# A change to a kernel

A Trainium2 kernel in raw Bass. Each change is traced through the code before it is run; then its result is given, and at the end why.

## The inputs

From the reference program:

~~~python
kernel_name = 'mk_metaformer_d4_conv_nchw256_r4_5ba5d0'
~~~

The reference program's inputs, by name, type and shape:

~~~text
x: float32 [8, 64, 16, 16]
L0_conv_qkv_w: float32 [192, 64, 1, 1]
L0_conv_qkv_b: float32 [192]
L0_conv_dw3_w: float32 [192, 1, 3, 3]
L0_conv_dw3_b: float32 [192]
L0_conv_pw3_w: float32 [192, 24, 1, 1]
L0_conv_pw3_b: float32 [192]
L0_conv_dw5_w: float32 [192, 1, 5, 5]
L0_conv_dw5_b: float32 [192]
L0_conv_pw5_w: float32 [192, 24, 1, 1]
L0_conv_pw5_b: float32 [192]
L0_conv_proj_w: float32 [64, 192, 1, 1]
L0_conv_proj_b: float32 [64]
L0_ffn_gate_w: float32 [64, 8]
L0_ffn_gate_b: float32 [8]
L0_ffn_W1: float32 [8, 64, 128]
L0_ffn_b1: float32 [8, 128]
L0_ffn_W2: float32 [8, 128, 64]
L0_ffn_b2: float32 [8, 64]
L1_conv_w1: float32 [64, 64, 3, 3]
L1_conv_b1: float32 [64]
L1_conv_w2: float32 [72, 64, 3, 3]
L1_conv_b2: float32 [72]
L1_conv_wd: float32 [64, 64, 3, 3]
L1_ffn_attention_mask: float32 [8, 1, 1, 1024]
L1_ffn_wr: float32 [64, 1]
L1_ffn_br: float32 [1]
L1_ffn_w1: float32 [64, 256]
L1_ffn_b1: float32 [256]
L1_ffn_w2: float32 [256, 64]
L1_ffn_b2: float32 [64]
L2_conv_weight: float32 [256, 64]
L2_conv_bias: float32 [256]
L2_ffn_Wr: float32 [64, 8]
L2_ffn_br: float32 [8]
L2_ffn_W1: float32 [8, 64, 64]
L2_ffn_b1: float32 [8, 64]
L2_ffn_g1: float32 [8, 64]
L2_ffn_be1: float32 [8, 64]
L2_ffn_m1: float32 [8, 64]
L2_ffn_v1: float32 [8, 64]
L2_ffn_W2: float32 [8, 64, 64]
L2_ffn_b2: float32 [8, 64]
L2_ffn_g2: float32 [8, 64]
L2_ffn_be2: float32 [8, 64]
L2_ffn_m2: float32 [8, 64]
L2_ffn_v2: float32 [8, 64]
L2_ffn_Wo: float32 [8, 64, 64]
L2_ffn_bo: float32 [8, 64]
L3_conv_w_in: float32 [64, 1, 3, 3]
L3_conv_b_in: float32 [64]
L3_conv_w_red: float32 [16, 64]
L3_conv_b_red: float32 [16]
L3_conv_w_span: float32 [9, 16]
L3_conv_b_span: float32 [9]
L3_conv_w_out: float32 [64, 1, 3, 3]
L3_conv_b_out: float32 [64]
L3_ffn_gate_w: float32 [64, 8]
L3_ffn_gate_b: float32 [8]
L3_ffn_w1: float32 [8, 64, 256]
L3_ffn_b1: float32 [8, 256]
L3_ffn_w2: float32 [8, 256, 64]
L3_ffn_b2: float32 [8, 64]
~~~

## The kernel

This version passes the check below. Parts that the changes do not touch are left out, as marked.

~~~python
from contextlib import ExitStack
import concourse.bass as bass
import numpy as np
from concourse import mybir
ALU = mybir.AluOpType
ACT = mybir.ActivationFunctionType
F32 = mybir.dt.float32
BF16 = mybir.dt.bfloat16
FP16 = mybir.dt.float16
I32 = mybir.dt.int32
AX = mybir.AxisListType
P = 128
B, C, H, W = 8, 64, 16, 16
NB = B // 2
PIX = H * W
COLS = NB * PIX
HC = COLS // 2
TILES = B * PIX // P
PITCH, PW = H + 2, W + 4
PROWS = 2 + NB * PITCH
AROWS = (NB - 1) * PITCH + H
E = 8
HD = 8
SCALES = 3
SAMPLES = 36
CG = 16
FH0, FH1, FH3 = 128, 256, 256
CAP = -(-5 * B * PIX // (4 * E))
TOPK = PIX // 2 - 1
GSCALE = 4096.0
BIG = 1.0e30
SECTIONS = [
    [("center", P), ("mean32", 32), ("spread", 4 * P), ("ident", P), ("ones", P), ("before", E * E), ("epsc", 1), ("epst", 1), ("epsa", 1), ("epsb", 1)],
    [("wq3", 3 * P), ("bq3", 3), ("wkv", 2 * P), ("bkv", SCALES * 2 * P), ("dw5", 75), ("db5", 3), ("dw3", 27), ("db3", 3),
     ("pwq", 6 * P), ("bqq", 3), ("pwkv", 12 * P), ("proj", 3 * P), ("bproj", 1), ("vkmask", P), ("headmask", 32), ("headspread", 4 * P)],
    [("gate0", 2 * E), ("gb0", E), ("w1_0", E * 2 * FH0), ("b1_0", E), ("w2_0", E * C), ("b2_0", C),
     ("sel24", E)],
    [("c1w", 9 * P), ("c1b", 1), ("c2w", 9 * 144), ("c2b", 72), ("pos", 2 * 72),
     ("qidx", 2), ("wd", 5 * C)],
    [("wr1", 2), ("br1", 1), ("before1", 2 * PIX), ("w1_1", 2 * FH1), ("b1_1", 2), ("w2_1", 2 * C), ("b2_1", 1)],
    [("ssw", 4 * P), ("ssb", 4)],
    [("wr2", E), ("br2", E), ("w1_2", E * P), ("w2_2", E * P), ("wo_2", E * P), ("bn1", 5 * E),
     ("bn2", 5 * E), ("bo2", P)],
    [("dwi", 9), ("dbi", 1), ("red", 32), ("bred", 1), ("span", 9 * P), ("dwo", 9), ("dbo", 1)],
    [("gate3", 2 * E), ("gb3", E), ("tri", P), ("w1_3", E * FH3), ("b1_3", E * 2), ("w2_3", E * 2 * C), ("b2_3", C)],
]
AT = {}
WIDTH = []
for _n, _s in enumerate(SECTIONS):
    _at = 0
    for _name, _cols in _s:
# ... lines 52 to 58 stand in the diff
        def sem(name):
            return ctx.enter_context(nc.semaphore(name))
        X = sb("X", [P, COLS])
        Y = sb("Y", [P, COLS])
        SQ = sb("SQ", [P, COLS])
        SD = sb("SD", [P, COLS])
        wconst = sb("wconst", [P, WIDTH[0]])
        wbuf = [sb(f"wbuf{i}", [P, max(w for n, w in enumerate(WIDTH) if n and n % 2 == i)]) for i in range(2)]
        wsb = [wconst if n == 0 else wbuf[n % 2] for n in range(len(SECTIONS))]
        PS = ctx.enter_context(nc.psum_tensor("PS", [P, 8 * 512], F32))
        def bank(n, cols=512):
            return PS[:, n * 512:n * 512 + cols]
        def wt(name, a=0, n=None, p0=0, p1=P):
            s, at, cols = AT[name]
            n = cols - a if n is None else n
            return wsb[s][p0:p1, at + a:at + a + n]
        x_in = sem("x_in")
        w_in = [sem(f"w_in{n}") for n in range(len(SECTIONS))]
        stored = sem("stored")
        ln_centered, ln_squared, ln_var, ln_sd, ln_rstd, ln_spread, ln_placed, ln_done = (sem(n) for n in (
            "ln_centered", "ln_squared", "ln_var", "ln_sd", "ln_rstd", "ln_spread", "ln_placed", "ln_done"))
        dve_step = sem("dve_step")
        act_step = sem("act_step")
        pool_step = sem("pool_step")
        steps = {"dve": 0, "act": 0, "pool": 0}
        def load_weights(sp, n):
            sp.dma_start(wsb[n][:, 0:WIDTH[n]], packs[n]).then_inc(w_in[n], 16)
        def after(eng, ins):
            steps["dve"] += 1
            ins.then_inc(dve_step, 1)
            eng.wait_ge(dve_step, steps["dve"])
        def after_act(eng, ins):
            steps["act"] += 1
            ins.then_inc(act_step, 1)
            eng.wait_ge(act_step, steps["act"])
        def after_pool(eng, ins):
            steps["pool"] += 1
            ins.then_inc(pool_step, 1)
            eng.wait_ge(pool_step, steps["pool"])
        def ln_pe(pe, n):
# ... lines 99 to 106 left out
            for h in range(2):
                pe.wait_ge(ln_rstd, 2 * n + h + 1)
                for q in range(4):
                    mm = pe.matmul(bank(2 + h)[:, q * P:(q + 1) * P], wt("spread", q * P, P), SD[:, h * P:(h + 1) * P],
# ... lines 111 to 153 left out
        with ExitStack() as sctx, nc.Block() as block:
            QKVP = [sb(f"QKVP{j}", [P, PROWS, PW], F32, sctx) for j in range(3)]
# ... lines 156 to 161 left out
            KSUM = sb("KSUM", [P, SCALES, NB, 32], F32, sctx)
# ... lines 163 to 166 left out
            padded, diag, ones_set, qkv_in, kv_ps, kv_biased, kv_ready, dw3_ps, d3_ready, d5_ready = (sem(n) for n in (
                "padded", "diag", "ones_set", "qkv_in", "kv_ps", "kv_biased", "kv_ready", "dw3_ps", "d3_ready", "d5_ready"))
            qkv_ps, q_ps, q_ready, vk_ps, vk_ready, den_ps, den_out, den_inv, num_ps, num_out, inv_ps, att_ready, proj_ps = (
                sem(n) for n in ("qkv_ps", "q_ps", "q_ready", "vk_ps", "vk_ready", "den_ps", "den_out", "den_inv", "num_ps",
                                 "num_out", "inv_ps", "att_ready", "proj_ps"))
            tap_ready, tap_used, d5a_ready = sem("tap_ready"), sem("tap_used"), sem("d5a_ready")
# ... lines 173 to 175 left out
            def _(sp):
                xv = x_dram.rearrange("(g b) c p -> g c b p", g=2)
                for g in range(2):
                    sp.dma_start(X[C * g:C * g + C, :].rearrange("c (b p) -> c b p", b=NB), xv[g]).then_inc(x_in, 16)
                for n in range(3):
                    load_weights(sp, n)
            @block.gpsimd
            def _(pool):
# ... lines 184 to 188 left out
                for m in range(27):
                    pool.tensor_scalar(DG[:, m, :], wt("ident"), wt("dw3", m, 1), None, ALU.mult).then_inc(diag, 1)
# ... lines 191 to 211 left out
            def _(pe):
# ... lines 213 to 223 left out
                def kv_group(s, g):
# ... lines 225 to 227 left out
                    for i in range(2):
# ... lines 229 to 233 left out
                        else:
                            for j in range(3):
                                r0 = g * PITCH + i * (H // 2)
                                src = D3[j][:, cc] if s == 1 else D5[j][:, r0:r0 + H // 2, :].rearrange("p r w -> p (r w)")
                                mm = pe.matmul(o, src, wt("pwkv", ((s - 1) * 3 + j) * 2 * P, 2 * P),
# ... lines 239 to 281 left out
                def queries(s):
                    for h in range(2):
                        if s == 2:
                            pe.wait_ge(q_ready, 3 + h)
                        for j in range(3):
                            src = D3[j][:, h * HC:(h + 1) * HC] if s == 1 else acc_images(D5[j], h)
                            mm = pe.matmul(bank(4 + h), wt("pwq", ((s - 1) * 3 + j) * P, P), src,
# ... lines 289 to 324 left out
            def _(act):
# ... lines 326 to 330 left out
                for j in range(3):
                    for h in range(2):
                        act.wait_ge(qkv_ps, 2 * j + h + 1)
                        src = bank(qbank[2 * j + h])
                        if j == 0:
                            act.activation(QR[0][:, h * HC:(h + 1) * HC], src, ACT.Relu, bias=wt("bqq", 0, 1)).then_inc(q_ready, 1)
                        act.activation(pair(QKVP[j], h, 2, 2), images(src), ACT.Identity, bias=wt("bq3", j, 1)).then_inc(qkv_in, 1)
                for j in range(3):
                    act.wait_ge(qkv_in, 2 * j + 2)
                    for i in range(GTAPS):
                        m = VTAPS + i
                        src = QKVP[j][:, m // 5:m // 5 + AROWS, m % 5:m % 5 + W]
                        if i == 0:
                            if j >= 2:
                                act.wait_ge(d5_ready, j - 1)
                            act.activation(D5B[j % 2][:, :, :], src, ACT.Identity, bias=wt("db5", j, 1), scale=wt("dw5", j * 25 + m, 1)).then_inc(tap_ready, 1)
# ... lines 347 to 350 left out
                        act.activation(TAP[n % 2][:, :, :], src, ACT.Copy, scale=wt("dw5", j * 25 + m, 1)).then_inc(tap_ready, 1)
# ... lines 352 to 364 left out
                def numerators(s):
                    for bp in range(2):
                        n = 2 * s + bp
                        act.wait_ge(num_ps, n + 1)
                        act.activation(ATT[s][:, bp * HC:(bp + 1) * HC], bank(2), ACT.Copy).then_inc(num_out, 1)
# ... lines 370 to 378 left out
            def _(dve):
# ... lines 380 to 382 left out
                def kv_bias(s):
                    for g in range(NB):
                        n = 4 * s + g
                        dve.wait_ge(kv_ps, n + 1)
                        bias = wt("bkv", s * 2 * P, 2 * P).rearrange("p (o c) -> p o c", o=1).broadcast_to([P, 2, 2 * P])
                        dve.tensor_tensor(KV[:, s, g, :, 0:2 * P], bank(n % 2).rearrange("p (t c) -> p t c", t=2), bias,
                                          ALU.add).then_inc(kv_biased, 1)
                def mask_vk(s):
                    for bp in range(2):
                        n = 2 * s + bp
                        dve.wait_ge(vk_ps, n + 1)
                        for i in range(2):
                            ps = bank(6 + n % 2)[:, i * 129:(i + 1) * 129]
                            dve.tensor_tensor(VK[:, s, 2 * bp + i, :], ps[:, 0:P], wt("vkmask"), ALU.mult)
                            ins = dve.tensor_scalar(KSUM[:, s, 2 * bp + i, :], wt("headmask"), ps[:, P:P + 1], None, ALU.mult)
                        ins.then_inc(vk_ready, 1)
# ... lines 399 to 408 left out
                def depthwise5(j):
                    for m in range(VTAPS):
                        src = QKVP[j][:, m // 5:m // 5 + AROWS, m % 5:m % 5 + W]
                        w = wt("dw5", j * 25 + m, 1)
                        if m == 0:
                            after(dve, dve.tensor_scalar(D5[j][:, :, :], src, w, None, ALU.mult))
                        else:
                            ins = dve.scalar_tensor_tensor(out=D5[j][:, :, :], in0=src, scalar=w, in1=D5[j][:, :, :],
                                                           op0=ALU.mult, op1=ALU.add)
                            if m < VTAPS - 1:
                                after(dve, ins)
                            else:
                                ins.then_inc(d5a_ready, 1)
# ... lines 422 to 441 left out
        def softmax_dve(dve, LG, RED, n, exps, k, summed):
            mx = RED[:, 0:n].rearrange("p (t o) -> p t o", o=1)
            after(dve, dve.tensor_reduce(RED[:, 0:n], LG[:, :, :], AX.X, ALU.max))
            dve.tensor_tensor(LG[:, :, :], LG[:, :, :], mx.broadcast_to([P, n, E]), ALU.subtract).then_inc(exps, 1)
# ... lines 446 to 448 left out
            after(dve, dve.tensor_tensor(LG[:, :, :], LG[:, :, :], mx.broadcast_to([P, n, E]), ALU.mult))
        def rank_dve(dve, PR, CMP, CMP2, RANK):
            shape = [P, TILES, E, E]
            ej = PR[:, :, :].rearrange("p t (o j) -> p t o j", o=1).broadcast_to(shape)
            ee = PR[:, :, :].rearrange("p t (e o) -> p t e o", o=1).broadcast_to(shape)
            low = wt("before").rearrange("p (o e j) -> p o e j", o=1, e=E).broadcast_to(shape)
            dve.tensor_tensor(CMP[:, :, :, :], ej, ee, ALU.is_gt)
            after(dve, dve.tensor_tensor(CMP2[:, :, :, :], ej, ee, ALU.is_equal))
# ... lines 457 to 459 left out
        with ExitStack() as sctx, nc.Block() as block:
            LG = sb("LG", [P, TILES, E], F32, sctx)
# ... lines 462 to 472 left out
            g_ps, g_exp, g_sum, cw_ready, cwt_ps, cwt_in, hid_ps, hid_in, bc_ps, hs_ready, hs_used, f0_ps, cast0, cwt3_ps = (
                sem(n) for n in ("g_ps", "g_exp", "g_sum", "cw_ready", "cwt_ps", "cwt_in", "hid_ps", "hid_in",
                                 "bc_ps", "hs_ready", "hs_used", "f0_ps", "cast0", "cwt3_ps"))
            CH = 4
            zeroed = sem("zeroed")
            @block.sync
            def _(sp):
                load_weights(sp, 3)
# ... lines 481 to 485 left out
            def _(pe):
# ... lines 487 to 493 left out
                for q in range(4):
                    for i in range(4):
                        t = 4 * q + i
                        mm = pe.transpose(bank(q)[0:E, i * P:(i + 1) * P], LG[:, t, :], wt("ident"))
# ... lines 498 to 534 left out
            def _(act):
# ... lines 536 to 540 left out
                for q in range(4):
                    act.wait_ge(cwt_ps, q + 1)
                    act.activation(CWT[0:E, q * HC:(q + 1) * HC], bank(q)[0:E, :], ACT.Copy).then_inc(cwt_in, 1)
                for q in range(2):
                    act.wait_ge(cwt3_ps, q + 1)
                    act.activation(CWT3[0:3 * E, q * 1024:(q + 1) * 1024], bank(4 + q).bitcast(BF16)[0:3 * E, :], ACT.Copy).then_inc(cwt_in, 1)
# ... lines 547 to 552 left out
            def _(dve):
                ln_dve(dve, 1, flat)
                dve.wait_ge(w_in[2], 16)
                sel = wt("sel24").rearrange("p (e o) -> p e o", o=1).broadcast_to([P, E, P])
                dve.tensor_copy(SELB[:, :].rearrange("p (e m) -> p e m", e=E), sel).then_inc(cast0, 1)
                dve.tensor_copy(IDB[:, :], wt("ident"))
                dve.wait_ge(g_ps, 1)
                for bh in range(2):
                    gb = wt("gb0").rearrange("p (o e) -> p o e", o=1).broadcast_to([P, 8, E])
                    raw = bank(4, TILES * E).rearrange("p (r h e) -> p h r e", h=2, e=E)
                    ins = dve.tensor_tensor(LG[:, 8 * bh:8 * bh + 8, :], raw[:, bh], gb, ALU.add)
                after(dve, ins)
                softmax_dve(dve, LG, RED, TILES, g_exp, 1, g_sum)
                rank_dve(dve, LG, CMP, CMP2, RANK)
                after(dve, dve.tensor_scalar(RANK[:, :, :], RANK[:, :, :], 2.0, None, ALU.is_lt))
                dve.tensor_tensor(LG[:, :, :], LG[:, :, :], RANK[:, :, :], ALU.mult).then_inc(cw_ready, 1)
                dve.wait_ge(cw_ready, 1)
                after(dve, dve.tensor_copy(CW3[:, :, 0, :], LG[:, :, :]))
                after(dve, dve.tensor_tensor(RANK[:, :, :], LG[:, :, :], CW3[:, :, 0, :], ALU.subtract))
                after(dve, dve.tensor_copy(CW3[:, :, 1, :], RANK[:, :, :]))
                after(dve, dve.tensor_tensor(RANK[:, :, :], RANK[:, :, :], CW3[:, :, 1, :], ALU.subtract))
                dve.tensor_copy(CW3[:, :, 2, :], RANK[:, :, :]).then_inc(cast0, 1)
                for n in range(E * CH):
                    dve.wait_ge(hid_in, n + 1)
                    dve.wait_ge(bc_ps, n + 1)
                    if n >= 4:
                        dve.wait_ge(hs_used, n - 3)
                    dve.tensor_tensor(HS[:, n % 4, :], bank(5 + n % 3), HID[:, n % 2, :], ALU.mult).then_inc(hs_ready, 1)
                for bp in range(2):
                    c = slice(bp * HC, (bp + 1) * HC)
                    dve.wait_ge(f0_ps, bp + 1)
                    dve.tensor_tensor(X[:, c], bank(bp), X[:, c], ALU.add)
        with ExitStack() as sctx, nc.Block() as block:
            VTA = sb("VTA", [P, 5, TILES * P], F32, sctx)
            front = VTA[:, :, :].rearrange("p n c -> p (n c)")
            YP = front[:, 0:PROWS * PW].rearrange("p (r w) -> p r w", w=PW)
            shifted = [front[:, PROWS * (PW + k * W):PROWS * (PW + (k + 1) * W)].rearrange("p (r w) -> p r w", w=W) for k in range(5)]
            XS, HS3 = shifted[0:2], shifted[2:5]
            GX = sb("GX", [P, 2, 2, NB, 4, P], FP16, sctx)
            PY = sb("PY", [P, TILES, 72], F32, sctx)
            BASE = sb("BASE", [P, TILES, 72], F32, sctx)
            U0 = sb("U0", [P, TILES, 72], F32, sctx)
            U1 = sb("U1", [P, TILES, 72], F32, sctx)
            WC = sb("WC", [P, SAMPLES, TILES, 4], F32, sctx)
# ... lines 597 to 616 stand in the diff
            def _(pool):
                pool.memset(YP[:, :, :], 0.0).then_inc(y_pad, 1)
                for k in range(3):
                    pool.memset(HS3[k][:, :, :], 0.0).then_inc(h_pad, 1)
                for s in range(SAMPLES):
                    pool.wait_ge(u_ready, s + 1)
                    after_pool(pool, pool.tensor_tensor(V1[:, :, :, :], U[s % 2][:, :, 0:2, :], U[s % 2][:, :, 2:4, :], ALU.add))
                    if s >= 16 and s % 8 == 0:
                        pool.wait_ge(vt_ps, 4 * (s // 8 - 1))
                    pool.tensor_tensor(VAL[:, (s // 8) % 2, :, s % 8, :], V1[:, :, 0, :], V1[:, :, 1, :], ALU.add).then_inc(val_ready, 1)
                    steps["pool"] += 0
                    pool.wait_ge(val_ready, s + 1)
            @block.tensor
            def _(pe):
                ln_pe(pe, 2)
                pe.wait_ge(w_in[3], 16)
                for h in range(2):
                    pe.wait_ge(ln_done, 5 + h)
                    for m in range(9):
                        mm = pe.matmul(bank(4 + h), wt("c1w", m * P, P), pair(YP, h, 1 + m // 3, 1 + m % 3),
                                       start=(m == 0), stop=(m == 8))
                    mm.then_inc(c1_ps, 1)
                pe.wait_ge(xs_ready, 2)
                for n in range(2 * NB):
                    bl, qh = n // 2, n % 2
                    if n >= 4:
                        pe.wait_ge(gx_done, n - 3)
                    for k in range(4):
                        r0 = bl * PITCH + 2 + qh * (H // 2) + k // 2
                        src = XS[k % 2][:, r0:r0 + H // 2, :].rearrange("p r w -> p (r w)")
                        mm = pe.transpose(bank(n % 4)[:, k * P:(k + 1) * P], src, wt("ident"))
                    mm.then_inc(gx_ps, 1)
                pe.wait_ge(h_in, 6)
                pe.wait_ge(gx_done, 2 * NB)
                for g in range(NB):
                    for i in range(2):
                        for m in range(9):
                            r0 = g * PITCH + i * (H // 2) + 1 + m // 3
                            src = HS3[m % 3][:, r0:r0 + H // 2, :].rearrange("p r w -> p (r w)")
                            mm = pe.matmul(bank(g)[:, i * 144:(i + 1) * 144], src, wt("c2w", m * 144, 144),
                                           start=(m == 0), stop=(m == 8))
                    mm.then_inc(c2_ps, 1)
                pe.wait_ge(idx_ready, 1)
                for q in range(2):
# ... lines 661 to 676 stand in the diff
                    for half in range(2):
                        if s >= 2:
                            pe.wait_ge(u_ready, s - 1)
                        for i in range(8):
                            t = 8 * half + i
                            o = bank(4 + 2 * (s % 2) + half)[:, i * 64:(i + 1) * 64]
                            for qh in range(2):
                                for part in range(2):
                                    src = GX[:, part, qh, i // 2, :, half * C + g * CG:half * C + (g + 1) * CG]
                                    mm = pe.matmul(o, OH[:, s % 2, qh, t * P:(t + 1) * P], src,
                                                   start=(qh == 0 and part == 0), stop=(qh == 1 and part == 1))
                    mm.then_inc(ga_ps, 1)
                def contract(ch):
                    ns = min(8, SAMPLES - 8 * ch)
                    rows = ns * CG
# ... lines 692 to 721 stand in the diff
                act.wait_ge(w_in[3], 16)
                act.wait_ge(h_pad, 3)
                for h in range(2):
                    act.wait_ge(c1_ps, h + 1)
                    for k in range(3):
                        a, b = max(0, 1 - k), min(W, W + 1 - k)
                        act.activation(pair(HS3[k], h, 2, 0)[:, :, :, a:b], images(bank(4 + h))[:, :, :, a + k - 1:b + k - 1],
                                       ACT.Identity, bias=wt("c1b")).then_inc(h_in, 1)
                for n in range(2 * NB):
                    bl, qh = n // 2, n % 2
                    act.wait_ge(gx_ps, n + 1)
                    act.activation(GX[:, 0, qh, bl, :, :], bank(n % 4).rearrange("p (k c) -> p k c", k=4), ACT.Copy,
                                   scale=GSCALE).then_inc(gx_hi, 1)
# ... lines 735 to 759 stand in the diff
                ln_dve(dve, 2, padded_y)
                dve.wait_ge(w_in[3], 16)
# ... lines 762 to 770 stand in the diff
                    dve.scalar_tensor_tensor(out=GX[:, 1, qh, bl, :, :].rearrange("p k c -> p (k c)"), in0=bank(n % 4), scalar=GSCALE,
                                             in1=GX[:, 0, qh, bl, :, :].rearrange("p k c -> p (k c)"), op0=ALU.mult,
                                             op1=ALU.subtract).then_inc(gx_done, 1)
                bias = wt("c2b").rearrange("p (o q k) -> p o q k", o=1, q=1).broadcast_to([P, 2, 2, 72])
                for g in range(NB):
                    dve.wait_ge(c2_ps, g + 1)
                    o = PY[:, :, :].rearrange("p (h r) k -> p h r k", h=2)[:, :, 2 * g:2 * g + 2, :]
                    ins = dve.tensor_tensor(o, bank(g, 288).rearrange("p (r h k) -> p h r k", r=2, h=2), bias, ALU.add)
                after(dve, ins)
                pos = wt("pos").rearrange("p (o h k) -> p o h k", o=1, h=2).broadcast_to([P, B, 2, 72])
                pyv = PY[:, :, :].rearrange("p (b h) k -> p b h k", h=2)
                after(dve, dve.tensor_tensor(pyv, pyv, pos, ALU.add))
                after(dve, dve.tensor_scalar(BASE[:, :, :], PY[:, :, :], -0.5, 0.0, ALU.add, ALU.max))
                after(dve, dve.tensor_scalar(BASE[:, :, :], BASE[:, :, :], float(H - 2), 8388608.0, ALU.min, ALU.add))
                after(dve, dve.tensor_scalar(BASE[:, :, :], BASE[:, :, :], -8388608.0, None, ALU.add))
                after(dve, dve.scalar_tensor_tensor(out=IDX[:, :, :], in0=BASE[:, :, 0:36], scalar=float(W), in1=BASE[:, :, 36:72],
                                                    op0=ALU.mult, op1=ALU.add))
                dve.tensor_tensor(PY[:, :, :], PY[:, :, :], BASE[:, :, :], ALU.subtract).then_inc(idx_ready, 1)
                dve.wait_ge(idx_ready, 1)
                dve.tensor_scalar(U0[:, :, :], PY[:, :, :], -1.0, 1.0, ALU.mult, ALU.add)
                after(dve, dve.tensor_scalar(U1[:, :, :], PY[:, :, :], -1.0, 2.0, ALU.mult, ALU.add))
                dve.scalar_tensor_tensor(out=U0[:, :, :], in0=PY[:, :, :], scalar=1.0, in1=U0[:, :, :], op0=ALU.add, op1=ALU.min)
                after(dve, dve.scalar_tensor_tensor(out=U1[:, :, :], in0=PY[:, :, :], scalar=0.0, in1=U1[:, :, :],
                                                    op0=ALU.add, op1=ALU.min))
                dve.tensor_scalar(U0[:, :, :], U0[:, :, :], 0.0, None, ALU.max)
                after(dve, dve.tensor_scalar(U1[:, :, :], U1[:, :, :], 0.0, None, ALU.max))
                for k in range(4):
                    wy = (U0, U1)[k // 2][:, :, 0:36].rearrange("p t s -> p s t")
                    wx = (U0, U1)[k % 2][:, :, 36:72].rearrange("p t s -> p s t")
# ... lines 800 to 810 stand in the diff
                    if s >= 2:
                        dve.wait_ge(val_ready, s - 1)
                    for half in range(2):
                        o = U[s % 2][:, 8 * half:8 * half + 8, :, :].rearrange("p t k c -> p (t k) c")
                        src = bank(4 + 2 * (s % 2) + half).rearrange("p (k c) -> p k c", c=CG)
                        w = WC[:, s, 8 * half:8 * half + 8, :].rearrange("p t (k o) -> p (t k) o", o=1).broadcast_to([P, 32, CG])
                        ins = dve.tensor_tensor(o, src, w, ALU.mult)
                    ins.then_inc(u_ready, 1)
                compare(0)
                for s in range(SAMPLES):
                    if s + 1 < SAMPLES:
                        compare(s + 1)
# ... lines 823 to 829 stand in the diff
            WSEL = sb("WSEL", [P, TILES], F32, sctx)
            CNT = sb("CNT", [P, 2, TILES], F32, sctx)
            JUNK = sb("JUNK", [P, 2, TILES, PIX], F32, sctx)
            DIAG = sb("DIAG", [P, TILES, P], F32, sctx)
            DIAG2 = sb("DIAG2", [P, TILES, P], F32, sctx)
            WMB = sb("WMB", [P, COLS], F32, sctx)
            HID = sb("HID1", [P, 4, HC], F32, sctx)
            w_ps, dg_ready, row_ps, dg2_ready, wm_ps, wm_in, hid_ps, hid_in, hid_used, f_ps = (sem("s4_" + n) for n in (
                "w_ps", "dg_ready", "row_ps", "dg2_ready", "wm_ps", "wm_in", "hid_ps", "hid_in", "hid_used", "f_ps"))
            UNITS = [(bh, bp, m) for bp in range(2) for m in range(2) for bh in range(2)]
            @block.sync
            def _(sp):
                load_weights(sp, 5)
            @block.tensor
            def _(pe):
                ln_pe(pe, 3)
                pe.wait_ge(w_in[4], 16)
                for r in range(TILES // 2):
                    pe.wait_ge(ln_done, 7 + r // NB)
                    mm = pe.matmul(bank(4)[:, r * 2:(r + 1) * 2], Y[:, r * P:(r + 1) * P], wt("wr1"), start=True, stop=True)
                mm.then_inc(w_ps, 1)
                for q in range(4):
                    pe.wait_ge(dg_ready, q + 1)
                    pe.matmul(bank(q), wt("ones"), DIAG[:, 4 * q:4 * q + 4, :], start=True, stop=True).then_inc(row_ps, 1)
                pe.wait_ge(dg2_ready, 1)
                for bp in range(2):
                    for bh in range(2):
                        q = 2 * bh + bp
                        mm = pe.matmul(bank(6 + bp)[C * bh:C * bh + C, :], wt("ones", 0, C), DIAG2[:, 4 * q:4 * q + 4, :],
                                       start=True, stop=True)
# ... lines 860 to 878 left out
            def _(act):
                ln_act(act, 3, "epst")
                act.wait_ge(w_in[4], 16)
                for bp in range(2):
                    act.wait_ge(wm_ps, bp + 1)
                    act.activation(WMB[:, bp * HC:(bp + 1) * HC], bank(6 + bp), ACT.Copy).then_inc(wm_in, 1)
# ... lines 885 to 890 left out
            def _(dve):
# ... lines 892 to 894 left out
                for bh in range(2):
                    raw = bank(4, TILES).rearrange("p (r h) -> p h r", h=2)
                    ins = dve.tensor_scalar(WCOL[:, 8 * bh:8 * bh + 8], raw[:, bh], wt("br1"), None, ALU.add)
                after(dve, ins)
                for t in range(TILES):
                    ins = dve.tensor_scalar(DIAG[:, t, :], wt("ident"), WCOL[:, t:t + 1], None, ALU.mult)
                    if t % 4 == 3:
                        ins.then_inc(dg_ready, 1)
                for t in range(TILES):
# ... lines 904 to 906 left out
                    ins = dve.scalar_tensor_tensor(out=JUNK[:, 1, t, :], in0=row, scalar=WCOL[:, t:t + 1],
                                                   in1=wt("before1", (t % 2) * PIX, PIX), op0=ALU.is_equal, op1=ALU.mult,
                                                   accum_out=CNT[:, 1, t:t + 1])
                after(dve, ins)
# ... lines 911 to 913 left out
                for t in range(TILES):
                    ins = dve.tensor_scalar(DIAG2[:, t, :], wt("ident"), WSEL[:, t:t + 1], None, ALU.mult)
                ins.then_inc(dg2_ready, 1)
# ... lines 917 to 924 left out
        with ExitStack() as sctx, nc.Block() as block:
            GATES = [sb(f"GATE{k}", [P, COLS], F32, sctx) for k in range(4)]
            ST = sb("ST", [P, COLS], F32, sctx)
            gate_ps, gate_in = sem("s5_gate_ps"), sem("s5_gate_in")
            gbank = [4, 5, 6, 7, 0, 1, 2, 3]
            @block.sync
            def _(sp):
                load_weights(sp, 6)
# ... lines 933 to 965 left out
        with ExitStack() as sctx, nc.Block() as block:
            SUM = sb("SUM", [P, PIX], F32, sctx)
            LG = sb("LG2", [P, 2, E], F32, sctx)
# ... lines 969 to 973 left out
            BNT = [sb(f"BNT{i}", [P, E], F32, sctx) for i in range(2)]
# ... lines 975 to 977 left out
            (bn_sd, bn_done, sum_done, g_ps, g_exp, g_sum, g_ready, wt_ps, wt_in, wb_ps, wb_in, a_ps, a_in, b_ps, b_in, weighted,
             c_done, f_ps) = (sem("s6_" + n) for n in (
# ... lines 980 to 983 left out
            def _(sp):
                load_weights(sp, 7)
            @block.tensor
            def _(pe):
# ... lines 988 to 994 left out
                for h in range(2):
                    mm = pe.transpose(bank(5)[0:E, h * P:(h + 1) * P], LG[:, h, :], wt("ident"))
# ... lines 997 to 1024 left out
                for h in range(2):
                    rhs = WT[:, :].rearrange("p (o n) -> p o n", o=1).broadcast_to([E, 2, PIX])
                    pe.matmul(bank(h), wt("bo2", 0, P, 0, E), rhs, start=False, stop=True).then_inc(f_ps, 1)
            @block.scalar
            def _(act):
# ... lines 1030 to 1036 left out
                act.activation(WT[:, :], bank(5)[0:E, 0:PIX], ACT.Copy).then_inc(wt_in, 1)
                for q in range(4):
                    act.wait_ge(wb_ps, q + 1)
                    act.activation(WB[:, 2 * q:2 * q + 2, :], bank(4 + q).rearrange("p (e n) -> p e n", e=2), ACT.Copy).then_inc(wb_in, 1)
# ... lines 1041 to 1059 left out
            def _(dve):
# ... lines 1061 to 1064 left out
                dve.tensor_copy(SEL2[:, :, :], wt("ident", 0, E, 0, E).rearrange("p (e o) -> p e o", o=1).broadcast_to([E, E, P]))
                dve.wait_ge(bn_sd, 2)
                for i in range(2):
# ... lines 1068 to 1072 left out
                    ins = dve.tensor_tensor(BNT[i][:, :], BNT[i][:, :], wt(name, 2 * E, E), ALU.add)
                ins.then_inc(bn_done, 1)
                dve.wait_ge(g_ps, 1)
                br = wt("br2").rearrange("p (o e) -> p o e", o=1).broadcast_to([P, 2, E])
# ... lines 1077 to 1081 left out
                for n in range(NU):
# ... lines 1083 to 1085 left out
                    w = WB[:, n // 2, :].rearrange("p (o n) -> p o n", o=1).broadcast_to([P, 2, PIX])
# ... lines 1087 to 1092 left out
        with ExitStack() as sctx, nc.Block() as block:
# ... lines 1094 to 1098 left out
            y_pad, pads, diag, ones_set, z_ps, z_in, r_ps, r_in, k_ps, k_used, o_ready, o_ps = (sem("s7_" + n) for n in (
                "y_pad", "pads", "diag", "ones_set", "z_ps", "z_in", "r_ps", "r_in", "k_ps", "k_used", "o_ready", "o_ps"))
# ... lines 1101 to 1103 left out
            def _(sp):
                load_weights(sp, 8)
            @block.gpsimd
            def _(pool):
                pool.memset(YP[:, :, :], 0.0).then_inc(y_pad, 1)
# ... lines 1109 to 1111 left out
                for i, name in enumerate(("dwi", "dwo")):
                    for m in range(9):
                        pool.tensor_scalar(DGI[:, 9 * i + m, :], wt("ident"), wt(name, m, 1), None, ALU.mult).then_inc(diag, 1)
# ... lines 1115 to 1152 left out
            def _(dve):
                dve.memset(R[32:33, :], 1.0).then_inc(ones_set, 1)
                dve.wait_ge(y_pad, 1)
# ... lines 1156 to 1174 left out
        with ExitStack() as sctx, nc.Block() as block:
            LG = sb("LG8", [P, TILES, E], F32, sctx)
# ... lines 1177 to 1181 left out
            TOT = sb("TOT", [P, 3, TILES, E], F32, sctx)
            GATE = sb("GATE8", [P, 2, TILES], F32, sctx)
            DIAG = sb("DIAG8", [P, TILES, P], F32, sctx)
# ... lines 1185 to 1190 left out
            (g_ps, g_exp, g_sum, oh_ready, cum_ps, nm_ready, t_ps, t_in, yu_in, scale_ready, sc_ps, sc_in, hid_ps, hid_in_a, hid_in_v,
             hid_used, f_ps) = (sem("s8_" + n) for n in (
                "g_ps", "g_exp", "g_sum", "oh_ready", "cum_ps", "nm_ready", "t_ps", "t_in", "yu_in", "scale_ready", "sc_ps", "sc_in",
# ... lines 1194 to 1196 left out
            zeroed = sem("s8_zeroed")
# ... lines 1198 to 1202 left out
            def _(pe):
# ... lines 1204 to 1209 left out
                pe.wait_ge(oh_ready, 1)
# ... lines 1211 to 1213 left out
                for k in range(2):
# ... lines 1215 to 1217 left out
                    for q in range(4):
                        for i in range(4):
                            mm = pe.transpose(bank(q)[0:E, i * P:(i + 1) * P], (OH8, RANK)[k][:, 4 * q + i, :], wt("ident"))
# ... lines 1221 to 1253 left out
            def _(act):
# ... lines 1255 to 1258 left out
                for bh in range(2):
                    act.activation(YU[0:C, bh * COLS:(bh + 1) * COLS], Y[C * bh:C * bh + C, :], ACT.Copy).then_inc(yu_in, 1)
                act.wait_ge(g_exp, 1)
                act.activation(LG[:, :, :], LG[:, :, :], ACT.Exp).then_inc(g_sum, 1)
                for k in range(2):
                    for q in range(4):
                        act.wait_ge(t_ps, 4 * k + q + 1)
                        o = OHT[0:E, q * HC:(q + 1) * HC] if k == 0 else YU[C:C + E, q * HC:(q + 1) * HC]
                        act.activation(o, bank(q)[0:E, :], ACT.Copy).then_inc(t_in, 1)
# ... lines 1268 to 1273 left out
                for bp in range(2):
                    act.wait_ge(sc_ps, bp + 1)
                    act.activation(SCB[:, bp * HC:(bp + 1) * HC], bank(6 + bp), ACT.Copy).then_inc(sc_in, 1)
            @block.vector
            def _(dve):
# ... lines 1279 to 1281 left out
                for bh in range(2):
                    gb = wt("gb3").rearrange("p (o e) -> p o e", o=1).broadcast_to([P, 8, E])
                    raw = bank(4, TILES * E).rearrange("p (r h e) -> p h r e", h=2, e=E)
                    ins = dve.tensor_tensor(LG[:, 8 * bh:8 * bh + 8, :], raw[:, bh], gb, ALU.add)
                after(dve, ins)
                softmax_dve(dve, LG, RED, TILES, g_exp, 1, g_sum)
                rank_dve(dve, LG, CMP, CMP2, RANK)
                dve.tensor_scalar(OH8[:, :, :], RANK[:, :, :], 1.0, None, ALU.is_lt).then_inc(oh_ready, 1)
                dve.wait_ge(oh_ready, 1)
# ... lines 1291 to 1295 left out
                for i, d in enumerate((1, 2, 4, 8)):
                    src, dst = TOT[:, i % 2], TOT[:, (i + 1) % 2]
                    dve.tensor_copy(dst[:, 0:d, :], src[:, 0:d, :])
                    after(dve, dve.tensor_tensor(dst[:, d:TILES, :], src[:, d:TILES, :], src[:, 0:TILES - d, :], ALU.add))
# ... lines 1300 to 1305 left out
                for t in range(TILES):
                    ins = dve.tensor_scalar(DIAG[:, t, :], wt("ident"), GATE[:, 0, t:t + 1], None, ALU.mult)
                ins.then_inc(scale_ready, 1)
# ... lines 1309 to 1316 left out
                for bp in range(2):
# ... lines 1318 to 1322 left out
                    after(dve, dve.tensor_tensor(MASK[:, :], FIN[:, 0, :], FIN[:, 0, :], ALU.is_equal))
# ... lines 1324 to 1329 left out
        with nc.Block() as block:
            @block.sync
            def _(sp):
                ov = out_dram.rearrange("(g b) c p -> g c b p", g=2)
                for g in range(2):
                    sp.dma_start(ov[g], X[C * g:C * g + C, :].rearrange("c (b p) -> c b p", b=NB)).then_inc(stored, 16)
                sp.wait_ge(stored, 32)
def pack_weights(v):
    packs = [np.zeros((P, w), np.float32) for w in WIDTH]
    def put(name, a, p0=0, at=0):
# ... lines 1340 to 1343 left out
        packs[s][p0:p0 + a.shape[0], c0 + at:c0 + at + a.shape[1]] = a
# ... lines 1345 to 1352 left out
    def rows(name, a, at=0):
        put(name, np.broadcast_to(np.asarray(a).reshape(1, -1), (P, np.asarray(a).size)), 0, at)
# ... lines 1355 to 1357 left out
    put("ident", eye)
    put("center", eye - blocks / C)
    put("mean32", np.kron(np.eye(2, dtype=f), np.full((C, 16), 1.0 / C, f)))
    for q in range(4):
        for bh in range(2):
            put("spread", np.ones((1, C), f), 32 * q + 16 * bh, q * P + C * bh)
# ... lines 1364 to 1367 left out
    ch = [np.array([g * 24 + j * HD + e for g in range(8) for e in range(HD)]) for j in range(3)]
    qkv_w = v["L0_conv_qkv_w"][:, :, 0, 0]
    for j in range(3):
        diag2("wq3", qkv_w[ch[j]].T, j * P)
        twice("bq3", v["L0_conv_qkv_b"][ch[j]][:, None], j)
        for k in ("3", "5"):
            w = v[f"L0_conv_dw{k}_w"][ch[j], 0]
            twice("dw" + k, w.reshape(C, -1), j * w.shape[1] * w.shape[2])
            twice("db" + k, v[f"L0_conv_dw{k}_b"][ch[j]][:, None], j)
    for i in range(2):
        diag2("wkv", qkv_w[ch[1 + i]].T, i * P)
    for s, (w, b) in enumerate((("qkv_w", "qkv_b"), ("pw3_w", "pw3_b"), ("pw5_w", "pw5_b"))):
        b = v["L0_conv_" + b]
        rows("bkv", np.concatenate([b[ch[1]], b[ch[1]], b[ch[2]], b[ch[2]]]), s * 2 * P)
        twice("bqq", b[ch[0]][:, None], s)
# ... lines 1383 to 1403 left out
    rows("gb0", v["L0_ffn_gate_b"])
    rows("before", np.tril(np.ones((E, E), f), -1))
# ... lines 1406 to 1413 left out
    order = np.array([(s * 2 + xy) for xy in range(2) for s in range(SAMPLES)])
# ... lines 1415 to 1418 left out
    rows("c2b", v["L1_conv_b2"][order])
    pix = np.arange(P)
    tap = np.arange(SAMPLES) % 9
    for h in range(2):
        py = (pix // W + h * H // 2)[:, None] + (tap // 3 - 1)[None]
        px = (pix % W)[:, None] + (tap % 3 - 1)[None]
        put("pos", np.concatenate([py, px], 1).astype(f), 0, h * 72)
        put("qidx", (pix + h * P)[:, None].astype(f), 0, h)
    wd = v["L1_conv_wd"].reshape(C, 4, CG, 9).transpose(1, 3, 2, 0).reshape(SAMPLES * CG, C)
# ... lines 1428 to 1430 left out
    rows("br1", v["L1_ffn_br"])
# ... lines 1432 to 1443 left out
    rows("br2", v["L2_ffn_br"])
# ... lines 1445 to 1454 left out
    diag2("red", v["L3_conv_w_red"].T, 0)
    put("bred", v["L3_conv_b_red"][:, None], 0)
    put("bred", v["L3_conv_b_red"][:, None], 16)
    for k in range(9):
        a = np.broadcast_to(v["L3_conv_w_span"][k][:, None], (16, C))
        put("span", a, 0, k * P)
        put("span", a, 16, k * P + C)
        put("span", np.broadcast_to(v["L3_conv_b_span"][k:k + 1, None], (1, P)), 32, k * P)
    twice("dwo", v["L3_conv_w_out"].reshape(C, 9))
    twice("dbo", v["L3_conv_b_out"][:, None])
    diag2("gate3", v["L3_ffn_gate_w"])
    rows("gb3", v["L3_ffn_gate_b"])
    put("tri", np.triu(np.ones((P, P), f)))
    put("w1_3", v["L3_ffn_w1"].transpose(1, 0, 2))
    for e in range(E):
        put("w1_3", np.full((1, FH3), -BIG, f), C + e, e * FH3)
        for m in range(2):
            put("b1_3", v["L3_ffn_b1"][e, m * P:(m + 1) * P, None], 0, 2 * e + m)
            put("w2_3", v["L3_ffn_w2"][e, m * P:(m + 1) * P], 0, (2 * e + m) * C)
    put("b2_3", v["L3_ffn_b2"])
    return packs
def kernel(**inputs):
    import concourse.bacc as bacc
    from concourse.bass_utils import run_bass_kernel_spmd
    v = {k: np.asarray(a) for k, a in inputs.items()}
    nc = bacc.Bacc("TRN2", target_bir_lowering=False, num_devices=1)
    arrays = {"x_dram": np.ascontiguousarray(v["x"]).reshape(B, C, PIX)}
    x_dram = nc.dram_tensor("x_dram", (B, C, PIX), F32, kind="ExternalInput").ap()
    packs = []
    for n, a in enumerate(pack_weights(v)):
# ... lines 1485 to 1490 stand in the diff
~~~

## The check

Each version is built for the chip and then run in the instruction-level simulator with its race detector on. The run must end, and the outputs must be finite and agree with the reference within bounds. A version can fail by a data race, a semaphore race, a deadlock, NaN or inf, wrong values, a read of memory that it has not written, or a refusal by the build. The simulator fills memory that was never written with NaN and refuses most reads of bytes that still belong to an earlier tile. The race detector takes semaphore waits and drains, with what follows from them, as order. Queue order serves between TensorE's matmuls and transposes, except in the row-tile case below; on another engine it does not order a compute instruction's write after an earlier compute instruction's read, whatever the distance. It also counts as data races, when nothing orders them, two engines on one PSUM bank and 32-partition quadrant, reads included; two matmuls from different row tiles of one tiling mode into one bank and quadrant; and two Pool instructions in which different Q7 cores both read or both write the same 16 partitions, the cores being counted from each operand's start partition. A wait on an engine's compute instruction covers its earlier compute instructions. Most reads of SBUF or PSUM bytes last written under another tensor's name are refused, padding included.

## Change 1, to the kernel above

~~~diff
--- before.py
+++ after.py
@@ -52,7 +52,7 @@
         AT[_name] = (_n, _at, _cols)
         _at += _cols
     WIDTH.append(_at)
-def build(nc, x_dram, packs, out_dram):
+def build(nc, x_dram, packs, idx_dram, out_dram):
     with ExitStack() as ctx:
         def sb(name, shape, dt=F32, where=None):
             return (where or ctx).enter_context(nc.sbuf_tensor(name, shape, dt))
@@ -597,20 +597,28 @@
             IDX = sb("IDX", [P, TILES, SAMPLES], FP16, sctx)
             IDXT = sb("IDXT", [SAMPLES, TILES * P], FP16, sctx)
             IDH = sb("IDH", [P, P], FP16, sctx)
-            SELH = sb("SELH", [SAMPLES, SAMPLES * P], FP16, sctx)
-            BC = sb("BC", [P, 2, 2048], FP16, sctx)
+            NBC = 4
+            BC = sb("BC", [P, NBC, TILES * P], FP16, sctx)
             OH = sb("OH", [P, 2, 2, 2048], FP16, sctx)
             U = [a[:, :].rearrange("p (t k c) -> p t k c", t=TILES, k=4) for a in (SQ, SD)]
             V1 = sb("V1", [P, TILES, 2, CG], F32, sctx)
             VAL = sb("VAL", [P, 2, TILES, 8, CG], F32, sctx)
-            (y_pad, c1_ps, h_in, h_pad, c2_ps, gx_ps, gx_hi, gx_done, idx_ready, cast1, idxt_ps, idxt_in, bcx_ps, bcx_in,
+            (y_pad, c1_ps, h_in, h_pad, c2_ps, gx_ps, gx_hi, gx_done, idx_ready, cast1, idxt_ps, idxt_in, idx_out,
              oh_ready, oh_used, ga_ps, u_ready, u_used, val_ready, vt_ps, vt_in, dc_ps, xs_ready) = (
                 sem("s3_" + n) for n in ("y_pad", "c1_ps", "h_in", "h_pad", "c2_ps", "gx_ps", "gx_hi", "gx_done", "idx_ready",
-                "cast1", "idxt_ps", "idxt_in", "bcx_ps", "bcx_in", "oh_ready", "oh_used", "ga_ps", "u_ready", "u_used",
+                "cast1", "idxt_ps", "idxt_in", "idx_out", "oh_ready", "oh_used", "ga_ps", "u_ready", "u_used",
                 "val_ready", "vt_ps", "vt_in", "dc_ps", "xs_ready"))
+            bc_in = [sem(f"bc_in{i}") for i in range(NBC)]
             @block.sync
             def _(sp):
                 load_weights(sp, 4)
+                sp.wait_ge(idxt_in, 2)
+                sp.dma_start(idx_dram, IDXT[:, :]).then_inc(idx_out, 16)
+                sp.wait_ge(idx_out, 16)
+                for s in range(SAMPLES):
+                    if s >= NBC:
+                        sp.wait_ge(oh_ready, s - NBC + 1)
+                    sp.dma_start(BC[:, s % NBC, :], idx_dram[s:s + 1, :].broadcast_to([P, TILES * P])).then_inc(bc_in[s % NBC], 16)
             def padded_y(h):
                 return pair(YP, h, 2, 2), images
             @block.gpsimd
@@ -661,16 +669,6 @@
                     for i in range(8):
                         mm = pe.transpose(bank(6 + q).bitcast(FP16)[0:SAMPLES, i * P:(i + 1) * P], IDX[:, 8 * q + i, :], IDH[:, :])
                     mm.then_inc(idxt_ps, 1)
-                pe.wait_ge(idxt_in, 2)
-                def spread(s):
-                    for q in range(2):
-                        n = 2 * s + q
-                        if n >= 1:
-                            pe.wait_ge(bcx_in, n)
-                        for i in range(2):
-                            c = (2 * q + i) * 512
-                            mm = pe.matmul(bank(2 + i), SELH[:, s * P:(s + 1) * P], IDXT[:, c:c + 512], start=True, stop=True)
-                        mm.then_inc(bcx_ps, 1)
                 def gather(s):
                     g = s // 9
                     pe.wait_ge(oh_ready, s + 1)
@@ -692,30 +690,31 @@
                     pe.wait_ge(val_ready, 8 * ch + ns)
                     for q in range(4):
                         n = 4 * ch + q
-                        if n >= 1:
-                            pe.wait_ge(vt_in, n)
+                        if n >= 2:
+                            pe.wait_ge(vt_in, n - 1)
                         for i in range(4):
                             src = VAL[:, ch % 2, 4 * q + i, 0:ns, :].rearrange("p s c -> p (s c)")
-                            mm = pe.transpose(bank(1)[0:rows, i * P:(i + 1) * P], src, wt("ident"))
+                            mm = pe.transpose(bank(q % 2)[0:rows, i * P:(i + 1) * P], src, wt("ident"))
                         mm.then_inc(vt_ps, 1)
                     return rows
-                spread(0)
-                for s in range(SAMPLES):
-                    if s + 1 < SAMPLES:
-                        spread(s + 1)
-                    gather(s)
-                    if s >= 9 and s % 8 == 1:
-                        contract(s // 8 - 1)
-                contract(4)
-                pe.wait_ge(vt_in, 20)
-                for bp in range(2):
-                    for ch in range(5):
-                        rows = P if ch < 4 else 64
+                def project(ch):
+                    rows = P if ch < 4 else 64
+                    pe.wait_ge(vt_in, 4 * ch + 4)
+                    for bp in range(2):
                         for bh in range(2):
                             mm = pe.matmul(bank(2 + bp)[C * bh:C * bh + C, :], wt("wd", ch * C, C, 0, rows),
                                            VTA[0:rows, ch, (2 * bh + bp) * HC:(2 * bh + bp + 1) * HC],
                                            start=(ch == 0), stop=(ch == 4))
-                    mm.then_inc(dc_ps, 1)
+                        mm.then_inc(dc_ps, 1)
+                for s in range(SAMPLES):
+                    gather(s)
+                    if s >= 9 and s % 8 == 1:
+                        contract(s // 8 - 1)
+                    if s >= 12 and s % 8 == 4:
+                        project(s // 8 - 1)
+                contract(4)
+                project(3)
+                project(4)
             @block.scalar
             def _(act):
                 ln_act(act, 2, "epsc")
@@ -735,25 +734,13 @@
                 for q in range(2):
                     act.wait_ge(idxt_ps, q + 1)
                     act.activation(IDXT[:, q * 1024:(q + 1) * 1024], bank(6 + q).bitcast(FP16)[0:SAMPLES, :], ACT.Copy).then_inc(idxt_in, 1)
-                def spread(s):
-                    for q in range(2):
-                        n = 2 * s + q
-                        act.wait_ge(bcx_ps, n + 1)
-                        if s >= 2:
-                            act.wait_ge(oh_ready, s - 1)
-                        act.activation(BC[:, s % 2, q * 1024:(q + 1) * 1024], PS[:, 1024:2048], ACT.Copy).then_inc(bcx_in, 1)
                 def evac(ch):
                     rows = P if ch < 4 else 64
                     for q in range(4):
                         act.wait_ge(vt_ps, 4 * ch + q + 1)
-                        act.activation(VTA[0:rows, ch, q * 512:(q + 1) * 512], bank(1)[0:rows, :], ACT.Copy).then_inc(vt_in, 1)
-                spread(0)
-                for s in range(SAMPLES):
-                    if s + 1 < SAMPLES:
-                        spread(s + 1)
-                    if s >= 9 and s % 8 == 1:
-                        evac(s // 8 - 1)
-                evac(4)
+                        act.activation(VTA[0:rows, ch, q * 512:(q + 1) * 512], bank(q % 2)[0:rows, :], ACT.Copy).then_inc(vt_in, 1)
+                for ch in range(5):
+                    evac(ch)
             @block.vector
             def _(dve):
                 dve.wait_ge(y_pad, 1)
@@ -762,9 +749,7 @@
                 dve.wait_ge(ln_done, 6)
                 for k in range(2):
                     dve.tensor_copy(XS[k][:, :, :], YP[:, :, 2 + k:2 + k + W]).then_inc(xs_ready, 1)
-                dve.tensor_copy(IDH[:, :], wt("ident"))
-                sel = wt("ident", 0, SAMPLES, 0, SAMPLES).rearrange("p (s o) -> p s o", o=1).broadcast_to([SAMPLES, SAMPLES, P])
-                dve.tensor_copy(SELH[:, :].rearrange("p (s m) -> p s m", s=SAMPLES), sel).then_inc(cast1, 1)
+                dve.tensor_copy(IDH[:, :], wt("ident")).then_inc(cast1, 1)
                 for n in range(2 * NB):
                     bl, qh = n // 2, n % 2
                     dve.wait_ge(gx_hi, n + 1)
@@ -800,11 +785,11 @@
                     ins = dve.scalar_tensor_tensor(out=WC[:, :, :, k], in0=wy, scalar=1.0 / GSCALE, in1=wx, op0=ALU.mult, op1=ALU.mult)
                 after(dve, ins)
                 def compare(s):
-                    dve.wait_ge(bcx_in, 2 * s + 2)
+                    dve.wait_ge(bc_in[s % NBC], 16 * (s // NBC + 1))
                     if s >= 2:
                         dve.wait_ge(ga_ps, s - 1)
                     for qh in range(2):
-                        ins = dve.tensor_scalar(OH[:, s % 2, qh, :], BC[:, s % 2, :], wt("qidx", qh, 1), None, ALU.is_equal)
+                        ins = dve.tensor_scalar(OH[:, s % 2, qh, :], BC[:, s % NBC, :], wt("qidx", qh, 1), None, ALU.is_equal)
                     ins.then_inc(oh_ready, 1)
                 def weigh(s):
                     dve.wait_ge(ga_ps, s + 1)
@@ -823,7 +808,7 @@
                     weigh(s)
                 for bp in range(2):
                     c = slice(bp * HC, (bp + 1) * HC)
-                    dve.wait_ge(dc_ps, bp + 1)
+                    dve.wait_ge(dc_ps, 8 + bp + 1)
                     dve.scalar_tensor_tensor(out=X[:, c], in0=bank(2 + bp), scalar=0.0, in1=X[:, c], op0=ALU.max, op1=ALU.add)
         with ExitStack() as sctx, nc.Block() as block:
             WCOL = sb("WCOL", [P, TILES], F32, sctx)
@@ -1485,6 +1470,7 @@
         arrays[f"pack{n}_dram"] = a
         packs.append(nc.dram_tensor(f"pack{n}_dram", a.shape, F32, kind="ExternalInput").ap())
     out = nc.dram_tensor("out_dram", (B, C, PIX), F32, kind="ExternalOutput").ap()
-    build(nc, x_dram, packs, out)
+    idx_dram = nc.dram_tensor("idx_dram", (SAMPLES, TILES * P), FP16, kind="Internal").ap()
+    build(nc, x_dram, packs, idx_dram, out)
     r = run_bass_kernel_spmd(nc, [arrays], core_ids=[0])
     return r.results[0]["out_dram"].reshape(B, C, H, W)
~~~

### Trace

1. The hunks in order.
- `build` gains `idx_dram`.
- The sampling block drops `SELH`, widens `BC` from 2 to `NBC` = 4 slots, swaps semaphores `bcx_ps` and `bcx_in` for `idx_out`, and adds `bc_in[0..3]`.
- `sp` stores `IDXT` to DRAM and broadcasts row s into `BC[:, s % 4]`.
- PE loses `spread` and its `idxt_in` wait.
- `contract` alternates banks 0 and 1.
- `project(ch)` accumulates in banks 2 and 3 between gathers.
- ACT loses `spread`; `evac` reads `bank(q % 2)`.
- DVE drops the `SELH` copy, and `cast1` moves to the `IDH` copy.
- `compare` waits on `bc_in`; the final read waits for `dc_ps` 9 and 10.
- `kernel` creates an Internal fp16 tensor of 36 x 2048.

2. Space and names. `SELH` had 36*128*2 = 9216 bytes per partition. `BC` grows from 8192 to 16384, so the net is 1024 bytes less. The unpacked tuple has 23 names and the string list has the same 23 in the same order. Semaphores grow by 3 net; the printed ones total about 150, against the 256 that the Trainium skill's overview gives. No printed line still reads `SELH` or a `bcx` semaphore.

3. Does the store read a complete `IDXT`? ACT increments `idxt_in` once per half, columns 0:1024 and 1024:2048, all 36 rows. `sp.wait_ge(idxt_in, 2)` covers both. The DMA goes SBUF to DRAM with equal shape and dtype, legal from the sync queue. The skill page on DMA says two DMAs are not ordered by sharing a queue and that only the full 16 shows landing. `sp.wait_ge(idx_out, 16)` stands before the first load, so every DRAM read follows the write.

4. Broadcast load. The source is a `[1, 2048]` fp16 row repeated over 128 partitions; a source may repeat, and the destination names each byte once. Each run is 4096 contiguous bytes, with no cast. The row holds index t*128+p in order, because transposes i of half q land at column q*1024+i*128. The old `spread` delivered the same column order. Indices reach 14*16+14 = 238, exact in fp16, so `is_equal` against `qidx` keeps its meaning.

5. `BC` slots by hand. For s = 0..3 there are no waits: four slots, four semaphores. At s = 4, `sp` waits `oh_ready` >= 1, made by the second comparison of `compare(0)`, which covers the first, so slot 0 is free. At s = 20 it waits 17, meaning `compare(16)` is complete, slot 0 again. At s = 35 it waits 32, meaning `compare(31)`, slot 3. On DVE, `compare(20)` waits `bc_in[0]` >= 96; slot 0 was loaded for 0, 4, 8, 12, 16, 20, six loads of 16. `compare(35)` waits `bc_in[3]` >= 144, nine loads. Could two loads share a semaphore in flight? Load s+4 is issued only after `compare(s)`, which itself waited for load s in full. The counts cannot mix.

6. The lost PE wait `pe.wait_ge(idxt_in, 2)`. It guarded banks 6 and 7, which ACT reads for `IDXT` and `gather(1)` overwrites. Is that write now loose? PE waits `oh_ready` 1 before `gather(0)`; that follows `compare(0)`, then `bc_in[0]` 16, then the load issued by `sp` after `idxt_in` 2. The order survives by that longer chain, so ACT's reads precede every gather.

7. The `cast1` move. The identity `IDH` must precede the index transposes. PE waits `idx_ready` 1, incremented on DVE well after the `IDH` copy, and a wait on a compute instruction covers that engine's earlier compute instructions. Nothing depends on the removed selector.

8. `contract` banks. The tile number n = 4*ch+q has n % 2 = q % 2. For n = 0 and 1 there is no `vt_in` wait; earlier content of banks 0 and 1 was the offset convolution, read by DVE before `idx_ready`, which PE waited. Earlier still, `GX` readers of those banks were closed by `gx_done` 8. For n = 2 PE waits `vt_in` 1, so bank 0 has been read. For n = 9 it waits 8, that is tiles 0..7 read, including 7 on bank 1. For n = 19 it waits 18, which includes tile 17. PE writing one bank while ACT reads the other is not a same-bank conflict.

9. `project` order and data. At s = 9, 17, 25, 33 come contracts 0..3; at s = 12, 20, 28 come projects 0..2; after the loop come contract 4, project 3, project 4. Each `project(ch)` waits `vt_in` 4*ch+4: 4, 8, 12, 16, 20, so all four column groups of `VTA[:, ch]` are written. For ch 4, `rows` is 64 in contract (4 samples * 16), evac and project alike, so no unwritten row enters the product.

10. Accumulation flags across the interleaving. Could an intervening matmul clear the bits in bank 2 or 3? Per the skill page on PSUM, a starting matmul clears only its own bank and the quadrants written. Gathers use banks 4..7, contracts banks 0 and 1. Within bank 2+bp, bh = 0 writes partitions 0..63 and bh = 1 writes 64..127, disjoint quadrant pairs, each with `start` at ch 0 only. Projections 1..4 add. The summation order over ch is the old one. The operand partitions start at 0 in every chunk, so no different row tiles meet there.

11. `VTA` aliases `YP`, `XS` and `HS3` through `front`. The first evac begins to overwrite them, and ACT no longer passes through `spread` waits. `evac(0)` waits `vt_ps` 1, produced by PE after its convolutions, after `xs_ready` 2 and after `idx_ready`. All PE reads of those views, and DVE's reads of `YP`, precede it. Pool's memsets were already awaited through `y_pad` and `h_pad`.

12. Deadlock trial. At s = 9, PE waits `val_ready` 8: DVE's `weigh(7)` needs `ga_ps` 8, already issued. At s = 12, `project(0)` needs ACT's evac 0, which needs only `vt_ps` 1..4 from contract 0. Pool at s = 16 waits `vt_ps` 4, at 32 waits 12, all issued before gathers 17 and 33. Contract 4 waits `val_ready` 36 after `gather(35)`. `sp` depends only on earlier compares. `compare(s+1)` needs `ga_ps` s, issued by `gather(s-1)`. No cycle appears.

13. Final read. `dc_ps` rises by 2 per project: 8 after project 3, then 9 when bank 2 is final and 10 when bank 3 is. DVE waits 9, reads bank 2, then waits 10, reads bank 3. While bank 2 is read, PE may write bank 3 only.

14. Weighing. Every count and every replaced wait closes. The riskiest new access is the reload of `BC[:, s % NBC, :]` beside the reads of `compare`, closed by `sp.wait_ge(oh_ready, s - NBC + 1)` and the per-slot `bc_in`. Residual doubt lies in the builder's handling of the Internal DRAM tensor and the broadcast of its row. The forecast is a pass.

Verdict before the run: it passes the check (chance of passing: 90 in 100).

### Result

The version passed the check.

## Why change 1 passed

A near version deadlocked:

~~~text
DeadlockException: Deadlock detected!
simulate(): machine quiescent with 7 timeline(s) still parked — deadlock:
  Core 0: DVE is stuck at I-4778 (TensorScalarPtr, kernel.py:811): s3_dc_ps (Sem184) is 8 and must be >= 9. Everything found on this core that adds to it has run; PE I-4339 (Matmult, kernel.py:705) is the last in program order.
  Core 0: ACT is stuck at I-4787 (EventSemaphore, just before kernel.py:116): barrier_Pool_Activation_PE_DVE_SP_release (Sem97) is 0 and must be >= 1. PL I-4796 (EventSemaphore) would add 4, but comes 1 instruction after I-4795, where PL is stuck; 6 more instructions would add to it.
[cut]
~~~

From that version to this one:

~~~diff
--- before.py
+++ after.py
@@ -714,4 +714,5 @@
                         project(s // 8 - 1)
                 contract(4)
+                project(3)
                 project(4)
             @block.scalar
~~~

`project(ch)` increments `dc_ps` once per `bp`, so two per chunk, and DVE now waits `dc_ps, 8 + bp + 1`, that is 9 and 10. Those values mean "chunk 4 done" only if all five chunks are projected. In the loop, `if s >= 12 and s % 8 == 4` fires at s = 12, 20 and 28, giving chunks 0, 1 and 2, hence 6. The next such s, 36, lies outside `range(SAMPLES)`, so chunk 3 needs the explicit `project(3)` after `contract(4)`. With it, `dc_ps` is 8, and `project(4)` makes 9 when bank 2 is final and 10 when bank 3 is.

The near version lacks that line: chunks 0, 1, 2 and 4 give 4 * 2 = 8. Its message says just this: `s3_dc_ps` "is 8 and must be >= 9", and everything that adds to it has run. ACT stands at a barrier release behind it. Its sums would also have lacked chunk 3 (not run past the wait).

The rule is in the code: a threshold must not exceed the increments that the loops really make, and must count those up to the work it stands for. The accumulation itself holds because `start` stands at ch 0 alone, and the PSUM page confines its clearing to the bank and quadrants written; the gathers and contracts use other banks.

On a chip. No chip run of this version is shown, and a pass in the simulator leaves that open.

The trace in hindsight. Step 13 decided it, with "8 after project 3, then 9", resting on the list in step 9: projects 0 to 2 in the loop, 3 and 4 after it. One phrase is false: step 12, "`sp` depends only on earlier compares"; it also waits `idxt_in` 2 and `idx_out` 16. Both are met before any compare, so no cycle follows. Step 2 sets about 150 printed semaphores against 256, but the message numbers `s3_dc_ps` Sem184 while it is 85th among the printed ones, so the margin is likely far smaller; the pass settles that it fits. Step 7 rests the `cast1` move on `idx_ready`. The pass also settles, for builder and simulator, the Internal tensor and the row broadcast.

To carry over. When an accumulation is split into calls spread through a loop with a modulo condition, list which chunks the loop reaches and which follow it, and compare the total increments with the final wait's threshold.
